# Degree and weighted column sums moved to single-row matmuls, with the last group's low-half count adds handed to the Pool engine

A Trainium2 kernel in raw Bass, reviewed for correctness before it was run.

## The reference

~~~python
import numpy as np
import jax
import jax.numpy as jnp
def _softmax(x, axis=-1):
    return jax.nn.softmax(x, axis=axis)
def _gelu(x):
    return jax.nn.gelu(x, approximate=True)
def _silu(x):
    return jax.nn.silu(x)
def _sigmoid(x):
    return jax.nn.sigmoid(x)
def _layernorm(x, axis=-1, eps=1e-05):
    m = jnp.mean(x, axis=axis, keepdims=True)
    v = jnp.var(x, axis=axis, keepdims=True)
    return (x - m) / jnp.sqrt(v + eps)
def _scatter_add(tgt, idx, src, axis=0):
    return tgt.at[idx].add(src)
def _segment_sum(src, seg, n):
    return jax.ops.segment_sum(src, seg, n)
kernel_name = 'mk_gnn_ffn_d1_gnn_r16_bedea1'
def setup_inputs(seed: int=0):
    np.random.seed(seed)
    _w = jnp.asarray
    def _rec_inputs():
        import jax
        import jax.numpy as jnp
        _gk = jax.random.key(seed)
        x = -0.0003019 + 1 * jax.random.normal(jax.random.fold_in(_gk, 1), (625, 1024), jnp.float32)
        src = jax.random.randint(jax.random.fold_in(_gk, 2), (10000,), 0, 625, jnp.int32)
        dst = jax.random.randint(jax.random.fold_in(_gk, 3), (10000,), 0, 625, jnp.int32)
        _o = jnp.argsort(dst, stable=True)
        src = src[_o]
        dst = dst[_o]
        return (x, src, dst)
    x, src, dst = _rec_inputs()
    def _L0_gnn_setup():
        import jax, jax.numpy as jnp
        import numpy as np
        N = 1250
        E = 20000
        D_IN = 1024
        D_OUT = 1024
        key = jax.random.key(seed)
        k1, k2, k3, k4 = jax.random.split(key, 4)
        x = jax.random.normal(k1, (N, D_IN), dtype=jnp.float32)
        edge_index = jax.random.randint(k2, (2, E), 0, N, dtype=jnp.int64)
        W = jax.random.normal(k3, (D_OUT, D_IN), dtype=jnp.float32) * (1.0 / np.sqrt(D_IN))
        b = jax.random.normal(k4, (D_OUT,), dtype=jnp.float32) * 0.01
        return {'x': x, 'edge_index': edge_index, 'W': W, 'b': b}
    _L0_gnn_all = _L0_gnn_setup()
    _L0_gnn_in = {k: v for k, v in _L0_gnn_all.items() if k in ('W', 'b')}
    del _L0_gnn_all
    def _L0_ffn_setup():
        import jax, jax.numpy as jnp
        import numpy as np
        B, S, D = (2, 128, 1024)
        E, K, H = (8, 4, 1024)
        SH = 2 * H
        def _silu(x):
            return x * jax.nn.sigmoid(x)
        def _swiglu(x, w1, b1, w2, b2):
            return _silu(x @ w1 + b1) * (x @ w2 + b2)
        def _moe(x, gate_w, exp_w1, exp_w3, exp_w2, sh_w1, sh_w3, sh_w2):
            b, s, d = x.shape
            t = b * s
            xt = x.reshape(t, d)
            scores = jax.nn.softmax(xt @ gate_w.T, axis=-1)
            topv, topi = jax.lax.top_k(scores, K)
            topv = topv / jnp.sum(topv, axis=-1, keepdims=True)
            combine = jnp.zeros((t, E), xt.dtype).at[jnp.arange(t)[:, None], topi].set(topv)
            g = _silu(jnp.einsum('td,edh->eth', xt, exp_w1))
            u = jnp.einsum('td,edh->eth', xt, exp_w3)
            yexp = jnp.einsum('eth,ehd->etd', g * u, exp_w2)
            routed = jnp.einsum('te,etd->td', combine, yexp)
            shared = _silu(xt @ sh_w1) * (xt @ sh_w3) @ sh_w2
            return (routed + shared).reshape(b, s, d)
        key = jax.random.key(seed)
        ks = jax.random.split(key, 24)
        f = lambda k, shape: jax.random.normal(k, shape, dtype=jnp.float32) * 0.02
        return {'x': jax.random.normal(ks[0], (B, S, D), dtype=jnp.float32), 'lin0_w': f(ks[1], (D, D)), 'lin0_b': f(ks[2], (D,)), 'swi1_w1': f(ks[3], (D, D)), 'swi1_b1': f(ks[4], (D,)), 'swi1_w2': f(ks[5], (D, D)), 'swi1_b2': f(ks[6], (D,)), 'gate_w': f(ks[7], (E, D)), 'exp_w1': f(ks[8], (E, D, H)), 'exp_w3': f(ks[9], (E, D, H)), 'exp_w2': f(ks[10], (E, H, D)), 'sh_w1': f(ks[11], (D, SH)), 'sh_w3': f(ks[12], (D, SH)), 'sh_w2': f(ks[13], (SH, D)), 'lin1_w': f(ks[14], (D, D)), 'lin1_b': f(ks[15], (D,)), 'swi2_w1': f(ks[16], (D, D)), 'swi2_b1': f(ks[17], (D,)), 'swi2_w2': f(ks[18], (D, D)), 'swi2_b2': f(ks[19], (D,))}
    _L0_ffn_all = _L0_ffn_setup()
    _L0_ffn_in = {k: v for k, v in _L0_ffn_all.items() if k in ('lin0_w', 'lin0_b', 'swi1_w1', 'swi1_b1', 'swi1_w2', 'swi1_b2', 'gate_w', 'exp_w1', 'exp_w3', 'exp_w2', 'sh_w1', 'sh_w3', 'sh_w2', 'lin1_w', 'lin1_b', 'swi2_w1', 'swi2_b1', 'swi2_w2', 'swi2_b2')}
    del _L0_ffn_all
    return {'x': x, 'src': src, 'dst': dst, 'L0_gnn_W': _L0_gnn_in['W'], 'L0_gnn_b': _L0_gnn_in['b'], 'L0_ffn_lin0_w': _L0_ffn_in['lin0_w'], 'L0_ffn_lin0_b': _L0_ffn_in['lin0_b'], 'L0_ffn_swi1_w1': _L0_ffn_in['swi1_w1'], 'L0_ffn_swi1_b1': _L0_ffn_in['swi1_b1'], 'L0_ffn_swi1_w2': _L0_ffn_in['swi1_w2'], 'L0_ffn_swi1_b2': _L0_ffn_in['swi1_b2'], 'L0_ffn_gate_w': _L0_ffn_in['gate_w'], 'L0_ffn_exp_w1': _L0_ffn_in['exp_w1'], 'L0_ffn_exp_w3': _L0_ffn_in['exp_w3'], 'L0_ffn_exp_w2': _L0_ffn_in['exp_w2'], 'L0_ffn_sh_w1': _L0_ffn_in['sh_w1'], 'L0_ffn_sh_w3': _L0_ffn_in['sh_w3'], 'L0_ffn_sh_w2': _L0_ffn_in['sh_w2'], 'L0_ffn_lin1_w': _L0_ffn_in['lin1_w'], 'L0_ffn_lin1_b': _L0_ffn_in['lin1_b'], 'L0_ffn_swi2_w1': _L0_ffn_in['swi2_w1'], 'L0_ffn_swi2_b1': _L0_ffn_in['swi2_b1'], 'L0_ffn_swi2_w2': _L0_ffn_in['swi2_w2'], 'L0_ffn_swi2_b2': _L0_ffn_in['swi2_b2']}
def reference(x, src, dst, L0_gnn_W, L0_gnn_b, L0_ffn_lin0_w, L0_ffn_lin0_b, L0_ffn_swi1_w1, L0_ffn_swi1_b1, L0_ffn_swi1_w2, L0_ffn_swi1_b2, L0_ffn_gate_w, L0_ffn_exp_w1, L0_ffn_exp_w3, L0_ffn_exp_w2, L0_ffn_sh_w1, L0_ffn_sh_w3, L0_ffn_sh_w2, L0_ffn_lin1_w, L0_ffn_lin1_b, L0_ffn_swi2_w1, L0_ffn_swi2_b1, L0_ffn_swi2_w2, L0_ffn_swi2_b2):
    import jax
    import jax.numpy as jnp
    def _L0_gnn_ref(x, edge_index, W, b):
        import jax, jax.numpy as jnp
        import numpy as np
        N = 1250
        E = 20000
        D_IN = 1024
        D_OUT = 1024
        num_nodes = x.shape[0]
        self_idx = jnp.arange(num_nodes, dtype=edge_index.dtype)
        ei = jnp.concatenate([edge_index, jnp.stack([self_idx, self_idx], axis=0)], axis=1)
        row, col = (ei[0], ei[1])
        h = jnp.einsum('nd,od->no', x, W) + b
        deg = jnp.zeros((num_nodes,), dtype=h.dtype).at[row].add(1.0)
        deg_inv_sqrt = deg ** (-0.5)
        norm = deg_inv_sqrt[row] * deg_inv_sqrt[col]
        msg = norm[:, None] * h[col]
        out = jax.ops.segment_sum(msg, row, num_segments=num_nodes)
        return out
    def _L0_ffn_ref(x, lin0_w, lin0_b, swi1_w1, swi1_b1, swi1_w2, swi1_b2, gate_w, exp_w1, exp_w3, exp_w2, sh_w1, sh_w3, sh_w2, lin1_w, lin1_b, swi2_w1, swi2_b1, swi2_w2, swi2_b2):
        import jax, jax.numpy as jnp
        import numpy as np
        B, S, D = (2, 128, 1024)
        E, K, H = (8, 4, 1024)
        SH = 2 * H
        def _silu(x):
            return x * jax.nn.sigmoid(x)
        def _swiglu(x, w1, b1, w2, b2):
            return _silu(x @ w1 + b1) * (x @ w2 + b2)
        def _moe(x, gate_w, exp_w1, exp_w3, exp_w2, sh_w1, sh_w3, sh_w2):
            b, s, d = x.shape
            t = b * s
            xt = x.reshape(t, d)
            scores = jax.nn.softmax(xt @ gate_w.T, axis=-1)
            topv, topi = jax.lax.top_k(scores, K)
            topv = topv / jnp.sum(topv, axis=-1, keepdims=True)
            combine = jnp.zeros((t, E), xt.dtype).at[jnp.arange(t)[:, None], topi].set(topv)
            g = _silu(jnp.einsum('td,edh->eth', xt, exp_w1))
            u = jnp.einsum('td,edh->eth', xt, exp_w3)
            yexp = jnp.einsum('eth,ehd->etd', g * u, exp_w2)
            routed = jnp.einsum('te,etd->td', combine, yexp)
            shared = _silu(xt @ sh_w1) * (xt @ sh_w3) @ sh_w2
            return (routed + shared).reshape(b, s, d)
        h = x @ lin0_w + lin0_b
        h = _swiglu(h, swi1_w1, swi1_b1, swi1_w2, swi1_b2)
        h = _moe(h, gate_w, exp_w1, exp_w3, exp_w2, sh_w1, sh_w3, sh_w2)
        h = h @ lin1_w + lin1_b
        h = _swiglu(h, swi2_w1, swi2_b1, swi2_w2, swi2_b2)
        return h
    edge_index = jnp.stack([src, dst])
    x = x + _L0_gnn_ref(_layernorm(x, axis=-1), edge_index, L0_gnn_W, L0_gnn_b)
    x = x + _L0_ffn_ref(_layernorm(x, axis=-1)[None], L0_ffn_lin0_w, L0_ffn_lin0_b, L0_ffn_swi1_w1, L0_ffn_swi1_b1, L0_ffn_swi1_w2, L0_ffn_swi1_b2, L0_ffn_gate_w, L0_ffn_exp_w1, L0_ffn_exp_w3, L0_ffn_exp_w2, L0_ffn_sh_w1, L0_ffn_sh_w3, L0_ffn_sh_w2, L0_ffn_lin1_w, L0_ffn_lin1_b, L0_ffn_swi2_w1, L0_ffn_swi2_b1, L0_ffn_swi2_w2, L0_ffn_swi2_b2)[0]
    return x
_drawn_inputs = setup_inputs
def setup_inputs(seed=0):
    import zlib
    import numpy as np
    out = dict(_drawn_inputs(seed))
    spreads = {}
    factors = {}
    for name, (base, spread) in spreads.items():
        noise = np.random.default_rng([zlib.crc32(name.encode()), seed]).standard_normal(out[name].shape)
        drawn = base * np.exp(spread * noise) if base else spread * noise
        out[name] = jnp.asarray(drawn.astype(out[name].dtype))
    for name, factor in factors.items():
        out[name] = (out[name] * factor).astype(out[name].dtype)
    return out
~~~

## The kernel before

This version passed the check below.

Parts that the change does not touch are left out, as marked.

~~~python
import concourse.bass as bass
from concourse import mybir
from contextlib import ExitStack
T = 625
D = 1024
EDGES = 10000
EXPERTS = 8
TOP = 4
P = 128
KC = D // P
TT = 125
NT = T // TT
HT = 314
TP = 2 * HT
EC = EDGES // TT
GROUPS = (32, 32, 16)
CAP = 344
WIDTHS = (CAP - 48, CAP - 32, CAP - 24, CAP - 16, CAP)
SLOT_TILES = [(0, P), (P, P), (2 * P, CAP - 2 * P)]
RING = 4
OV_SLOTS = P
OV_ROUNDS = -(-(T - CAP) // OV_SLOTS)
OV_ALL = OV_ROUNDS * OV_SLOTS
UNITS_UP = 2 * KC
UNITS_EXPERT = 3 * KC
U_GNN = 0
U_LIN0 = U_GNN + KC
U_SWI1 = U_LIN0 + KC
U_SHA = U_SWI1 + UNITS_UP
U_EXP = U_SHA + UNITS_EXPERT
U_SHB = U_EXP + EXPERTS * UNITS_EXPERT
U_LIN1 = U_SHB + UNITS_EXPERT
U_SWI2 = U_LIN1 + KC
UNITS = U_SWI2 + UNITS_UP
B_LIN0, B_S1A, B_S1B, B_LIN1, B_S2A, B_S2B = range(6)
def build(nc, x, src, dst, gnn_b, biases, gate, stream, out):
# ... lines 37 to 42 left out
    ALU = mybir.AluOpType
    ACT = mybir.ActivationFunctionType
    AX = mybir.AxisListType
    h_rows_dram = nc.dram_tensor("h_rows_dram", (T, D), f32).ap()
    y_dram = nc.dram_tensor("y_dram", (EXPERTS * CAP, D), f32).ap()
    ov_dram = nc.dram_tensor("ov_dram", (EXPERTS * OV_ALL, D), f32).ap()
    x1_dram = nc.dram_tensor("x1_dram", (T, D), f32).ap()
    ctx = ExitStack()
    with ctx:
        def sb(name, shape, dt):
            return ctx.enter_context(nc.sbuf_tensor(name, shape, dt))
        def sem(name):
            return ctx.enter_context(nc.semaphore(name))
# ... lines 56 to 95 left out
        acc = ctx.enter_context(nc.psum_tensor("acc", [P, 8, 512], f32))
        TPB = 4
# ... lines 98 to 113 left out
        OHR = 4
        oh_dst = scratch16[:, 0:OHR * 626].rearrange("p (s w) -> p s w", w=626)
        oh_src = scratch16[:, OHR * 626:OHR * 626 + OHR * HT].rearrange("p (s w) -> p s w", w=HT)
        onehot = yr.bitcast(f16)[:, 0:2 * NT * CAP].rearrange("p (e i c) -> p e i c", e=2, i=NT)
        iota = yr.bitcast(f16)[:, 3776:3776 + TP]
        tri = yr.bitcast(f16)[:, 4416:4416 + TT]
        full16 = yr.bitcast(f16)[:, 4544:4544 + P]
        lower = yr[:, 2336:2336 + 64].rearrange("p (e j) -> p e j", j=EXPERTS)
        cmp_gt = yr[:, 2400:2400 + 320].rearrange("p (i e j) -> p i e j", i=NT, e=EXPERTS)
        cmp_eq = yr[:, 2720:2720 + 320].rearrange("p (i e j) -> p i e j", i=NT, e=EXPERTS)
        pw = prod[:, :, :].rearrange("p s w -> p (s w)")
        dst_f = pw[:, 0:EC]
        src_f = pw[:, EC:2 * EC]
        src_m = pw[:, 2 * EC:3 * EC]
        src_v = pw[:, 3 * EC:4 * EC]
        idx_i = pw[:, 4 * EC:6 * EC].bitcast(i32)
        upper_i = [silu[:, 0:HT].bitcast(i32), pw[:, 6 * EC:6 * EC + HT].bitcast(i32)]
        lower_c = silu[:, HT:2 * HT]
        zeros = pw[:, 800:800 + HT // 2].bitcast(bf16)
        gnn_bb = yr[:, 0:D]
        def acc_dense(s):
            return acc[:, 2 * s:2 * s + 2, 0:HT]
        def halves(t):
            return t.rearrange("p (h n) -> p h n", h=2)
        def back_slot(k):
            return grow[0:TT, k, :] if k < 3 else yrow[0:TT, 0, :]
        def sum_slot(i):
            return yrow[0:TT, 1 + i % 2, :]
        def count_bank(g, i):
            return (NT * g + i) % 8
        def ysum(m):
            return rows[:, :, :].rearrange("p i d -> p (i d)")[:, m * TP:(m + 1) * TP]
        raw_loaded = [sem(f"raw_loaded{s}") for s in range(RING)]
        hi_split = sem("hi_split")
        lo_split = sem("lo_split")
        unit_done = sem("unit_done")
        const_ready = sem("const_ready")
        ident_zero = sem("ident_zero")
        tri_set = sem("tri_set")
        idx_loaded = sem("idx_loaded")
        x_loaded = sem("x_loaded")
        small_loaded = sem("small_loaded")
        onehot_ready = sem("onehot_ready")
        onehot_used = sem("onehot_used")
        counts_done = sem("counts_done")
        counts_read = sem("counts_read")
        banks_read = sem("banks_read")
        gnn_b_loaded = sem("gnn_b_loaded")
        counts_hi = sem("counts_hi")
        counts_lo = sem("counts_lo")
        deg_done = sem("deg_done")
        deg_root = sem("deg_root")
        dis_ready = sem("dis_ready")
        sums_done = sem("sums_done")
        act_chain = sem("act_chain")
        squares_ready = sem("squares_ready")
        var_ready = sem("var_ready")
        shift_ready = sem("shift_ready")
        root_ready = sem("root_ready")
        xn_ready = sem("xn_ready")
        xs_hi_ready = sem("xs_hi_ready")
        xs_lo_ready = sem("xs_lo_ready")
# ... lines 176 to 250 left out
        OVS = RING - 1
# ... lines 252 to 283 left out
        def _(sp):
# ... lines 285 to 290 left out
            with sp.Fori(1, UNITS // RING) as g:
                for s in range(RING):
                    sp.wait_ge(hi_split, g * RING + (s + 1 - RING))
                    sp.wait_ge(lo_split, g * RING + (s + 1 - RING))
                    sp.dma_start(raw[:, s, :],
                                 stream[bass.ds(g * RING + s, 1), :, :].rearrange("u p n -> (u p) n")
                                 ).then_inc(raw_loaded[s], 16)
        def arrived(eng, u, off):
            s = off % RING
            if isinstance(u, int):
                eng.wait_ge(raw_loaded[s], 16 * ((u + off) // RING + 1))
                if u + off >= RING:
                    eng.wait_ge(unit_done, u + off - RING + 1)
            else:
                eng.wait_ge(raw_loaded[s], u * (16 // RING) + 16 * (off // RING + 1))
                eng.wait_ge(unit_done, u + (off - RING + 1))
            return s
        def split_hi(u, off):
            s = arrived(nc.scalar, u, off)
            nc.scalar.activation(w_hi[:, s, :], raw[:, s, :], ACT.Copy).then_inc(hi_split, 1)
        def split_lo(u, off):
            s = arrived(nc.gpsimd, u, off)
# ... lines 313 to 319 left out
        def _(pool):
            pool.iota(iota[:, :], [[1, TP]], base=0, channel_multiplier=0,
                      allow_small_or_imprecise_dtypes=True).then_inc(const_ready, 1)
            pool.iota(tok_id[:, :], [[TT, NT]], base=0, channel_multiplier=1,
                      allow_small_or_imprecise_dtypes=True).then_inc(const_ready, 1)
            pool.memset(zeros[:, :], 0.0).then_inc(const_ready, 1)
            pool.memset(ones[:, :], 1.0).then_inc(const_ready, 1)
            pool.memset(ident[:, :], 0.0).then_inc(ident_zero, 1)
            pool.wait_ge(ident_zero, 1)
            pool.affine_select(out=ident[:, :], in_=ident[:, :], compare_op=ALU.not_equal, fill=1.0, base=0,
                               pattern=[[-1, P]], channel_multiplier=1).then_inc(const_ready, 1)
            pool.memset(slot_tok[:, :], 0).then_inc(const_ready, 1)
            for o in range(3):
                split_lo(0, o)
            for m in range(KC):
                split_lo(U_GNN, m + 3)
            pool.wait_ge(counts_done, 3)
            pool.memset(tri[0:TT, :], 1.0).then_inc(tri_set, 1)
            pool.memset(full16[:, :], 1.0).then_inc(tri_set, 1)
            pool.memset(lower[:, :, :], 1.0).then_inc(tri_set, 1)
            pool.wait_ge(tri_set, 3)
            pool.affine_select(out=tri[0:TT, :], in_=tri[0:TT, :], compare_op=ALU.is_gt, fill=0.0, base=0,
                               pattern=[[1, TT]], channel_multiplier=-1).then_inc(tri_set, 1)
            pool.affine_select(out=lower[:, :, :], in_=lower[:, :, :], compare_op=ALU.is_gt, fill=0.0,
                               base=0, pattern=[[1, EXPERTS], [-1, EXPERTS]],
                               channel_multiplier=0).then_inc(tri_set, 1)
            for u in range(U_LIN0, U_SHA):
                split_lo(u // RING * RING, u % RING + 3)
            def gather(e):
                pool.tensor_copy(now_tok[:, :], slot_tok[:, bass.ds(3 * e, 3)]).then_inc(now_ready, 1)
                pool.wait_ge(h_saved, 16)
# ... lines 351 to 429 left out
        def _(act):
# ... lines 431 to 435 left out
                                     accum_out=sums[0:TT, 0, i:i + 1])
            ins.then_inc(act_chain, 1)
            act.wait_ge(act_chain, 1)
            for i in range(NT):
                ins = act.activation(xs_hi[0:TT, i, :], rows[0:TT, i, :], ACT.Square, bias=sums[0:TT, 0, i:i + 1],
                                     accum_out=sums[0:TT, 1, i:i + 1])
            ins.then_inc(squares_ready, 1)
            act.wait_ge(var_ready, 1)
            act.activation(rstd[0:TT, :], mv[0:TT, :, 1], ACT.Sqrt).then_inc(root_ready, 1)
            act.wait_ge(shift_ready, 1)
            for i in range(NT):
                act.activation(rows[0:TT, i, :], rows[0:TT, i, :], ACT.Identity, scale=rstd[0:TT, i:i + 1],
                               bias=sums[0:TT, 2, i:i + 1]).then_inc(xn_ready, 1)
            for i in range(NT):
                act.wait_ge(counts_read, i + 1)
                act.activation(c_hi[0:TT, i, :], counts[0:TT, i, :], ACT.Copy).then_inc(counts_hi, 1)
            act.dma_start(gnn_bb[0:TT, :], gnn_b.partition_broadcast(TT)).then_inc(gnn_b_loaded, 16)
            act.wait_ge(deg_done, 1)
            act.activation(dis[0:TT, :], acc[0:TT, 0, 0:NT], ACT.Sqrt).then_inc(deg_root, 1)
            act.wait_ge(dis_ready, 1)
            act.wait_ge(xn_ready, NT)
            for i in range(NT):
                act.activation(xs_hi[0:TT, i, :], rows[0:TT, i, :], ACT.Copy,
                               scale=dis[0:TT, i:i + 1]).then_inc(xs_hi_ready, 1)
            act.wait_ge(xs_lo_ready, NT)
            act.dma_start(rows[0:TT, :, :], x.rearrange("(i p) d -> p i d", p=TT)).then_inc(x_again, 16)
            for m in range(KC):
                act.wait_ge(z_done, m + 1)
                act.activation(halves(b_hi[:, m, :]), acc_dense(m % 2), ACT.Copy).then_inc(z_hi, 1)
            for m in range(KC):
                split_hi(U_GNN, m + 3)
                act.wait_ge(unit_done, U_GNN + m + 1)
                if m >= 2:
                    act.wait_ge(gnn_tp, m - 1)
                act.activation(halves(prod[:, m % 2, :]), acc_dense(m % 2), ACT.Copy).then_inc(gnn_copy, 1)
            act.wait_ge(ln_var, 1)
            act.activation(rstd[0:TT, :], mv[0:TT, :, 1], ACT.Sqrt).then_inc(ln_root, 1)
            for i in range(NT):
                for q in range(2):
                    act.wait_ge(ln_tp, 2 * i + q + 1)
                    act.activation(a_hi[:, 4 * q:4 * q + 4, i * TT:(i + 1) * TT],
                                   acc[:, TPB + (2 * i + q) % 4, 0:500].rearrange("p (k t) -> p k t", k=4),
                                   ACT.Copy).then_inc(ln_hi, 1)
            act.wait_ge(gnn_x1, KC)
            act.dma_start(x1_dram.rearrange("(i p) d -> p i d", p=TT), rows[0:TT, :, :]).then_inc(x1_saved, 16)
# ... lines 481 to 488 left out
            def gated_pair(st, m, o_hi, b, last=False):
# ... lines 490 to 494 left out
                kw = {} if b is None else {"bias": bias[:, b, m:m + 1]}
                act.activation(halves(silu[:, :]), acc_dense(0), ACT.Silu, **kw).then_inc(st.silu, 1)
                if st.base + 2 * m + 4 < UNITS:
                    split_hi(st.base, 2 * m + 4)
                if o_hi is not None:
                    act.wait_ge(st.prod, m + 1)
                    act.activation(o_hi[:, m, :], prod[:, m % 2, :], ACT.Copy).then_inc(st.hi, 1)
            linear_hi(lin0, b_hi, B_LIN0)
            act.wait_ge(gate_loaded, 16)
            act.activation(gate_hi, gate_raw, ACT.Copy).then_inc(gate_split, 1)
            for m in range(KC):
                gated_pair(swi1, m, a_hi, B_S1A)
# ... lines 507 to 513 left out
            def expert_in_hi(e, m):
                act.wait_ge(xe_tp, e * KC + (m + 1))
                act.activation(e_hi[:, m, :], acc[:, TPB + 2 + m % 2, 0:CAP], ACT.Copy).then_inc(xe_hi, 1)
            for m in range(KC):
                split_hi(U_SHA + UNITS_UP, m + 3)
                act.wait_ge(unit_done, U_SHA + UNITS_UP + m + 1)
                if m == 0:
                    act.wait_ge(h_saved, 16)
                act.activation(halves(ysum(m)), acc_dense(m % 2), ACT.Copy).then_inc(sha_y, 1)
                expert_in_hi(0, m)
            def expert(e, nxt):
                base = e * UNITS_EXPERT + U_EXP
                for m in range(KC):
                    split_hi(base, 2 * m + 3)
                    act.wait_ge(unit_done, base + (2 * m + 1))
                    if m >= 1:
                        act.wait_ge(exp.prod, e * KC + m)
                    act.activation(silu[:, 0:CAP], acc[:, 2 * m % 4, 0:CAP], ACT.Silu).then_inc(exp.silu, 1)
                    split_hi(base, 2 * m + 4)
                    act.wait_ge(exp.prod, e * KC + (m + 1))
                    act.activation(g_hi[:, m, :], prod[:, m % 2, 0:CAP], ACT.Copy).then_inc(exp.hi, 1)
                for m in range(KC):
                    split_hi(base, UNITS_UP + m + 3)
                    act.wait_ge(unit_done, base + (UNITS_UP + m + 1))
                    if m >= 2:
                        act.wait_ge(y_tp, e * KC + (m - 1))
                    act.activation(prod[:, m % 2, 0:CAP], acc[:, m % 4, 0:CAP], ACT.Copy).then_inc(yt_copied, 1)
                    if nxt:
                        expert_in_hi(e + 1, m)
# ... lines 543 to 545 left out
            with act.If(fullest(act) > CAP):
                act.wait_ge(y_tp, EXPERTS * KC)
                with act.Fori(0, OV_ROUNDS) as c:
                    with act.Fori(0, EXPERTS) as e:
                        n = c * EXPERTS + e
                        def load_unit(j, count):
                            act.dma_start(ov_raw, stream[bass.ds(e * UNITS_EXPERT + U_EXP + j, 1), :, :]
                                          .rearrange("u p n -> (u p) n")).then_inc(ov_loaded, 16)
                            act.wait_ge(ov_loaded, count * 16 + 16)
                            act.activation(w_hi[:, OVS, :], ov_raw, ACT.Copy).then_inc(ov_hi, 1)
                            act.wait_ge(ov_unit, count + 1)
                        act.wait_ge(ov_xt, n + 1)
                        for q in range(2):
                            act.activation(e_hi[:, 4 * q:4 * q + 4, 0:OV_SLOTS],
                                           acc[:, TPB + 1 + q, :].rearrange("p (k t) -> p k t", k=4),
                                           ACT.Copy).then_inc(ov_xhi, 1)
                        with act.Fori(0, KC) as m:
                            load_unit(m * 2, n * UNITS_EXPERT + m * 2)
                            load_unit(m * 2 + 1, n * UNITS_EXPERT + m * 2 + 1)
                            act.activation(silu[:, 0:OV_SLOTS], acc[:, 0, 0:OV_SLOTS], ACT.Silu).then_inc(ov_silu, 1)
                            act.wait_ge(ov_prod, n * KC + m + 1)
                            act.activation(g_hi[:, bass.ds(m, 1), 0:OV_SLOTS].rearrange("p m t -> p (m t)"),
                                           prod[:, 0, 0:OV_SLOTS], ACT.Copy).then_inc(ov_ghi, 1)
                        with act.Fori(0, KC) as m:
                            load_unit(m + UNITS_UP, n * UNITS_EXPERT + m + UNITS_UP)
                            act.activation(prod[:, 1, 0:OV_SLOTS], acc[:, 0, 0:OV_SLOTS], ACT.Copy).then_inc(ov_yt, 1)
                act.wait_ge(ov_added, 2 * NT)
            for m in range(KC):
                gated_pair(shb, m, b_hi, None)
            for m in range(KC):
                split_hi(U_SHB + UNITS_UP, m + 3)
                act.wait_ge(shb_sum, m + 1)
                act.activation(a_hi[:, m, :], prod[:, m % 2, :], ACT.Copy).then_inc(shb_dhi, 1)
            act.dma_start(rows[0:TT, :, :], x1_dram.rearrange("(i p) d -> p i d", p=TT)).then_inc(x1_back, 16)
            linear_hi(lin1, b_hi, B_LIN1)
# ... lines 581 to 593 left out
        def _(dve):
# ... lines 595 to 606 left out
            def onehots(j, s):
                dve.tensor_scalar(oh_dst[0:TT, s, 0:T], iota[0:TT, 0:T], dst_f[0:TT, j], None, ALU.is_equal)
                dve.tensor_scalar(oh_src[0:TT, s, :], iota[0:TT, 0:HT], src_m[0:TT, j], src_v[0:TT, j],
                                  ALU.is_equal, ALU.mult).then_inc(onehot_ready, 1)
            def iteration(it):
                for s in range(OHR):
# ... lines 613 to 618 left out
                        onehots(bass.ds(it * OHR + s, 1), s)
            def decode(g, i):
                if i == 0:
                    dve.wait_ge(counts_done, g + 1)
                v = acc[0:TT, count_bank(g, i), 0:HT]
                upper = upper_i[i % 2][0:TT, :]
                low, high = counts[0:TT, i, 0:HT], counts[0:TT, i, HT:TP]
                link(dve.tensor_scalar(upper, v, 1.0 / 4096, -0.5 + 2.0 ** -13, ALU.mult, ALU.add))
                if g == 0:
                    dve.scalar_tensor_tensor(out=low, in0=upper, scalar=-4096.0, in1=v,
                                             op0=ALU.mult, op1=ALU.add).then_inc(banks_read, 1)
                    link(dve.tensor_copy(high, upper))
                    own = counts[0:TT, i, i * TT:(i + 1) * TT]
                    link(dve.tensor_tensor(own, own, ident[0:TT, 0:TT], ALU.add))
                else:
                    dve.scalar_tensor_tensor(out=lower_c[0:TT, :], in0=upper, scalar=-4096.0,
                                             in1=v, op0=ALU.mult, op1=ALU.add).then_inc(banks_read, 1)
                    dve.wait_ge(banks_read, NT * g + i + 1)
                    dve.tensor_tensor(low, low, lower_c[0:TT, :], ALU.add)
                    last = dve.tensor_tensor(high, high, upper, ALU.add)
                    if g == len(GROUPS) - 1:
                        last.then_inc(counts_read, 1)
                    else:
                        link(last)
            iteration(0)
            with dve.Fori(1, GROUPS[0] // OHR) as it:
                iteration(it)
            at = GROUPS[0] // OHR
            for g in range(1, len(GROUPS)):
                iteration(at)
                decode(g - 1, 0)
                decode(g - 1, 1)
                for i in range(2, NT):
                    iteration(at + i - 1)
                    decode(g - 1, i)
                done, at = at + NT - 1, at + GROUPS[g] // OHR
                if g == 1:
                    dve.wait_ge(squares_ready, 1)
                    dve.tensor_scalar(mv[0:TT, :, 1], sums[0:TT, 1, :], 1.0 / D, 1e-5, ALU.mult,
                                      ALU.add).then_inc(var_ready, 1)
                if done < at:
                    with dve.Fori(done, at) as it:
                        iteration(it)
                if g == 1:
                    dve.wait_ge(root_ready, 1)
                    link(dve.reciprocal(rstd[0:TT, :], rstd[0:TT, :]))
                    dve.tensor_tensor(sums[0:TT, 2, :], sums[0:TT, 0, :], rstd[0:TT, :],
                                      ALU.mult).then_inc(shift_ready, 1)
            for i in range(NT):
                decode(len(GROUPS) - 1, i)
            for i in range(NT):
                dve.wait_ge(counts_hi, i + 1)
                dve.tensor_tensor(c_lo[0:TT, i, :], counts[0:TT, i, :], c_hi[0:TT, i, :].bitcast(f32),
                                  ALU.subtract).then_inc(counts_lo, 1)
            dve.wait_ge(deg_root, 1)
            dve.reciprocal(dis[0:TT, :], dis[0:TT, :]).then_inc(dis_ready, 1)
            dve.wait_ge(dis_ready, 1)
            for i in range(NT):
                dve.wait_ge(xs_hi_ready, i + 1)
                dve.scalar_tensor_tensor(out=xs_lo[0:TT, i, :], in0=rows[0:TT, i, :], scalar=dis[0:TT, i:i + 1],
                                         in1=xs_hi[0:TT, i, :].bitcast(f32), op0=ALU.mult,
                                         op1=ALU.subtract).then_inc(xs_lo_ready, 1)
            dve.wait_ge(sums_done, 1)
            link(dve.tensor_tensor(brow[0:TT, :], acc[0:TT, 7, 0:NT], dis[0:TT, :], ALU.mult))
            for m in range(KC):
                dve.wait_ge(z_hi, m + 1)
                dve.tensor_tensor(halves(b_lo[:, m, :]), acc_dense(m % 2), halves(b_hi[:, m, :].bitcast(f32)),
                                  ALU.subtract).then_inc(z_lo, 1)
                if m == 2:
                    dve.wait_ge(x_again, 16)
                    dve.wait_ge(gnn_b_loaded, 16)
                if 2 <= m < 2 + NT:
                    r = rows[0:TT, m - 2, :]
                    last = dve.scalar_tensor_tensor(out=r, in0=gnn_bb[0:TT, :], scalar=brow[0:TT, m - 2:m - 1],
                                                    in1=r, op0=ALU.mult, op1=ALU.add)
                    if m == 1 + NT:
                        link(last)
            dve.wait_ge(z_done, KC)
            dve.memset(a_hi[:, :, T:TP].bitcast(f32), 0.0).then_inc(pads_zero, 1)
            dve.memset(a_lo[:, :, T:TP].bitcast(f32), 0.0).then_inc(pads_zero, 1)
            def tp_tokens(pair, i):
                b = TPB + 2 * pair + (i == 4)
                return acc[0:TT, b, (i % 4) * P:(i % 4) * P + P]
            last_stat = [None]
# ... lines 703 to 719 left out
            link(a)
            dve.tensor_scalar(mv[0:TT, :, 1], mv[0:TT, :, 1], 1e-5, None, ALU.add).then_inc(ln_var, 1)
            dve.wait_ge(ln_root, 1)
            link(dve.reciprocal(rstd[0:TT, :], rstd[0:TT, :]))
# ... lines 724 to 730 left out
            for i in range(NT):
                if i >= 3:
                    dve.wait_ge(ln_tp, 2 * (i - 2))
                dve.tensor_scalar(grow[0:TT, i % 3, :], rows[0:TT, i, :], mv[0:TT, i, 0:1], rstd[0:TT, i:i + 1],
                                  ALU.subtract, ALU.mult).then_inc(ln_rows, 1)
                if i >= 1:
                    ln_low(i - 1)
            ln_low(NT - 1)
            def linear_lo(st, o_hi, o_lo, b):
                for m in range(KC):
                    dve.wait_ge(st.hi, m + 1)
                    dve.scalar_tensor_tensor(out=halves(o_lo[:, m, :]), in0=acc_dense(m % 2),
                                             scalar=bias[:, b, m:m + 1], in1=halves(o_hi[:, m, :].bitcast(f32)),
                                             op0=ALU.add, op1=ALU.subtract).then_inc(st.lo, 1)
            def gated_pair(st, m, o_hi, o_lo, b, tp=None):
                dve.wait_ge(unit_done, st.base + 2 * m + 2)
                dve.wait_ge(st.silu, m + 1)
                if tp is not None and m >= 2:
                    dve.wait_ge(tp, m - 1)
                if b is None:
                    dve.tensor_tensor(halves(prod[:, m % 2, :]), acc_dense(1), halves(silu[:, :]),
                                      ALU.mult).then_inc(st.prod, 1)
                else:
                    dve.scalar_tensor_tensor(out=halves(prod[:, m % 2, :]), in0=acc_dense(1),
                                             scalar=bias[:, b, m:m + 1], in1=halves(silu[:, :]),
                                             op0=ALU.add, op1=ALU.mult).then_inc(st.prod, 1)
                if o_lo is not None:
                    dve.wait_ge(st.hi, m + 1)
# ... lines 759 to 871 left out
            def expert(e, nxt, prev=True):
                base = e * UNITS_EXPERT + U_EXP
                for m in range(KC):
                    dve.wait_ge(unit_done, base + (2 * m + 2))
                    dve.wait_ge(exp.silu, e * KC + (m + 1))
                    dve.tensor_tensor(prod[:, m % 2, 0:CAP], acc[:, (2 * m + 1) % 4, 0:CAP], silu[:, 0:CAP],
                                      ALU.mult).then_inc(exp.prod, 1)
                    dve.wait_ge(exp.hi, e * KC + (m + 1))
                    dve.tensor_tensor(g_lo[:, m, :], prod[:, m % 2, 0:CAP], g_hi[:, m, :].bitcast(f32),
# ... lines 881 to 893 left out
            def add_back(i):
                for k in range(TOP):
                    dve.wait_ge(back[k], 16 * (i + 1))
                    w = top_w[0:TT, k, i:i + 1]
                    if k == 0:
                        if i >= 2:
                            dve.wait_ge(sum_tp, 2 * (i - 1))
                        dve.tensor_scalar(sum_slot(i), back_slot(k), w, None, ALU.mult).then_inc(back_used, 1)
                    else:
                        dve.wait_ge(back_used, TOP * i + k)
                        dve.scalar_tensor_tensor(out=sum_slot(i), in0=back_slot(k), scalar=w,
                                                 in1=sum_slot(i), op0=ALU.mult,
                                                 op1=ALU.add).then_inc(back_used, 1)
            ys = rows[:, :, :].rearrange("p i d -> p (i d)")[:, 0:KC * TP].rearrange("p (k t) -> p k t", t=TP)
            def add_tile(i):
                for q in range(2):
                    dve.wait_ge(sum_tp, 2 * i + q + 1)
                    add_to_sum(TPB + q, i, q, sum_used)
            def add_to_sum(bank, i, q, done):
                y = ys[:, 4 * q:4 * q + 4, i * TT:(i + 1) * TT]
                return dve.tensor_tensor(y, y, acc[:, bank, 0:4 * TT].rearrange("p (k t) -> p k t", t=TT),
                                         ALU.add).then_inc(done, 1)
            with dve.If(fullest(dve) > CAP):
                main_chain = chain[:]
                chain[:] = [ov_chain, 0]
                dve.wait_ge(ov_ready, 1)
                with dve.Fori(0, OV_ROUNDS) as c:
                    with dve.Fori(0, EXPERTS) as e:
# ... lines 922 to 939 left out
                        with dve.Fori(0, KC) as m:
# ... lines 941 to 944 left out
                            dve.tensor_tensor(prod[:, 0, 0:OV_SLOTS], acc[:, 1, 0:OV_SLOTS], silu[:, 0:OV_SLOTS],
                                              ALU.mult).then_inc(ov_prod, 1)
                            dve.wait_ge(ov_ghi, n * KC + m + 1)
                            at = [t[:, bass.ds(m, 1), 0:OV_SLOTS].rearrange("p m t -> p (m t)")
# ... lines 949 to 965 left out
                for n in range(NT * TOP):
# ... lines 967 to 969 left out
                    if k == 0:
                        dve.tensor_scalar(ov_out[0:TT, :], ov_in[0:TT, :], w, None, ALU.mult).then_inc(ov_used, 1)
                    else:
                        dve.wait_ge(ov_used, n)
                        dve.scalar_tensor_tensor(out=ov_out[0:TT, :], in0=ov_in[0:TT, :], scalar=w,
                                                 in1=ov_out[0:TT, :], op0=ALU.mult, op1=ALU.add).then_inc(ov_used, 1)
                    if k == TOP - 1:
                        for q in range(2):
# ... lines 978 to 987 left out
            for m in range(KC):
# ... lines 989 to 991 left out
                dve.tensor_tensor(halves(prod[:, m % 2, :]), acc_dense(m % 2), halves(ysum(m)),
                                  ALU.add).then_inc(shb_sum, 1)
                dve.wait_ge(shb_dhi, m + 1)
                dve.tensor_tensor(a_lo[:, m, :], prod[:, m % 2, :], a_hi[:, m, :].bitcast(f32),
                                  ALU.subtract).then_inc(shb_dlo, 1)
            linear_lo(lin1, b_hi, b_lo, B_LIN1)
            def out_rows(m):
# ... lines 999 to 1003 left out
                r = rows[0:TT, 4, m * P:(m + 1) * P]
                dve.tensor_tensor(r, tp_tokens(m % 2, 4), r, ALU.add).then_inc(o_rows, 1)
            for m in range(KC):
                gated_pair(swi2, m, None, None, B_S2B, o_tp)
# ... lines 1008 to 1011 left out
        def _(pe):
            pe.wait_ge(const_ready, 6)
            n0 = 0
            for g, chunks in enumerate(GROUPS):
                outs = [acc[0:TT, count_bank(g, i), 0:HT] for i in range(NT)]
                for i in range(NT):
                    if NT * g + i >= 8:
                        pe.wait_ge(banks_read, NT * g + i - 7)
                    pe.matmul(outs[i], zeros[0:TT, 0:TT], zeros[0:TT, 0:HT], start=True, stop=False)
                with pe.Fori(n0 // OHR, (n0 + chunks) // OHR) as it:
                    for s in range(OHR):
                        pe.wait_ge(onehot_ready, it * OHR + (s + 1))
                        for i in range(NT):
                            last = pe.matmul(outs[i], oh_dst[0:TT, s, i * TT:(i + 1) * TT],
                                             oh_src[0:TT, s, :], start=False, stop=False)
                        last.then_inc(onehot_used, 1)
                for i in range(NT):
                    last = pe.matmul(outs[i], zeros[0:TT, 0:TT], zeros[0:TT, 0:HT], start=False, stop=True)
                last.then_inc(counts_done, 1)
                n0 += chunks
            def column_sums(bank, rhs, done):
                for r in range(NT):
                    for i in range(NT):
                        last = pe.matmul(acc[0:TT, bank, r:r + 1], counts[0:TT, i, r * TT:(r + 1) * TT], rhs(i),
                                         start=(i == 0), stop=(i == NT - 1))
                last.then_inc(done, 1)
            pe.wait_ge(counts_read, NT)
            column_sums(0, lambda i: ones[0:TT, 0:1], deg_done)
            pe.wait_ge(dis_ready, 1)
            column_sums(7, lambda i: dis[0:TT, i:i + 1], sums_done)
            def products(outs, hi, lo, x_hi, x_lo, first, last):
                for w, xs_ in ((hi, x_hi), (hi, x_lo), (lo, x_hi)):
                    for h, o in enumerate(outs):
                        ins = pe.matmul(o, w, xs_[h], start=(first and w is hi and xs_ is x_hi),
                                        stop=(last and w is lo))
                return ins
            for m in range(KC):
                if m >= 2:
                    pe.wait_ge(z_lo, m - 1)
                outs = [acc[:, 2 * (m % 2) + h, 0:HT] for h in range(2)]
                for i in range(NT):
                    if m == 0:
                        pe.wait_ge(counts_lo, i + 1)
                        pe.wait_ge(xs_lo_ready, i + 1)
                    c = [[cc[0:TT, i, h * HT:(h + 1) * HT] for h in range(2)] for cc in (c_hi, c_lo)]
                    last = products(outs, xs_hi[0:TT, i, m * P:(m + 1) * P], xs_lo[0:TT, i, m * P:(m + 1) * P],
                                    c[0], c[1], i == 0, i == NT - 1)
                last.then_inc(z_done, 1)
            def unit(u, off, x_hi, x_lo, banks, width, ready=None):
                s = off % RING
                if isinstance(u, int):
                    pe.wait_ge(hi_split, u + off + 1)
                    pe.wait_ge(lo_split, u + off + 1)
                else:
                    pe.wait_ge(hi_split, u + (off + 1))
                    pe.wait_ge(lo_split, u + (off + 1))
                outs = [acc[:, b, 0:width] for b in banks]
                for k in range(KC):
                    if ready is not None:
                        ready(k)
                    xx = [[t[:, k, h * width:(h + 1) * width] for h in range(len(banks))] for t in (x_hi, x_lo)]
                    last = products(outs, w_hi[:, s, k * P:(k + 1) * P], w_lo[:, s, k * P:(k + 1) * P],
                                    xx[0], xx[1], k == 0, k == KC - 1)
                last.then_inc(unit_done, 1)
            def dense(u, off, x_hi, x_lo, ready=None):
                unit(u, off, x_hi, x_lo, (2 * (off % 2), 2 * (off % 2) + 1), HT, ready)
            def both(hi, lo):
# ... lines 1079 to 1081 left out
                return ready
            def to_rows(src_t, pair, done):
                for i in range(NT):
                    b = TPB + 2 * pair + (i == 4)
                    last = pe.transpose(acc[0:TT, b, (i % 4) * P:(i % 4) * P + P],
                                        src_t[:, i * TT:(i + 1) * TT], ident[:, :])
                last.then_inc(done, 1)
            def gnn_turn(m):
                pe.wait_ge(gnn_copy, m + 1)
# ... lines 1091 to 1124 left out
            def gated(st, x_hi, x_lo, first_ready, after=None, freed=None):
                for m in range(KC):
                    if m >= 1:
                        pe.wait_ge(st.silu, m)
                    elif freed is not None:
                        freed()
# ... lines 1131 to 1138 left out
            pe.wait_ge(pads_zero, 2)
            linear(lin0, a_hi, a_lo, None, lambda: pe.wait_ge(gnn_copy, KC))
            def h_turn(m):
                pe.wait_ge(swi1.prod, m + 1)
# ... lines 1143 to 1145 left out
            gated(swi1, b_hi, b_lo, both(lin0.hi, lin0.lo), lambda m: h_turn(m - 1) if m >= 1 else None,
                  lambda: pe.wait_ge(lin0.lo, KC - 1))
            h_turn(KC - 1)
            def sha_extra(m):
# ... lines 1150 to 1198 left out
            for m in range(KC):
                if m >= 2:
                    pe.wait_ge(sha_y, m - 1)
                elif m == 0:
                    pe.wait_ge(sha.silu, KC)
                else:
                    pe.wait_ge(sha.prod, KC)
# ... lines 1206 to 1337 left out
def kernel(**inputs):
# ... lines 1339 to 1370 left out
    aps = {n: nc.dram_tensor(n + "_dram", a.shape, mybir.dt.from_np(a.dtype), kind="ExternalInput").ap()
           for n, a in arrays.items()}
    out = nc.dram_tensor("out_dram", (T, D), mybir.dt.float32, kind="ExternalOutput").ap()
# ... lines 1374 to 1377 left out
~~~

## The change

The change shortens the graph-layer prologue. In the last count group the addition of the low half moves from the Vector engine to the Pool engine, using two alternating `lower_c` buffers so that the two engines overlap. The column sums of `counts` become accumulating matmuls with a one-column weight. ScalarE copies the resulting row to SBUF, and five small transposes turn it into the per-partition layout. The sums for the bias term are turned only after the first `z` block, and `brow` is computed later to match.

~~~diff
--- before.py
+++ after.py
@@ -127,9 +127,10 @@
         src_m = pw[:, 2 * EC:3 * EC]
         src_v = pw[:, 3 * EC:4 * EC]
         idx_i = pw[:, 4 * EC:6 * EC].bitcast(i32)
         upper_i = [silu[:, 0:HT].bitcast(i32), pw[:, 6 * EC:6 * EC + HT].bitcast(i32)]
-        lower_c = silu[:, HT:2 * HT]
+        lower_c = [silu[:, HT:2 * HT], yr[:, 2400:2400 + HT]]
+        sum_row = silu[0:1, :]
         zeros = pw[:, 800:800 + HT // 2].bitcast(bf16)
         gnn_bb = yr[:, 0:D]
         def acc_dense(s):
             return acc[:, 2 * s:2 * s + 2, 0:HT]
@@ -156,8 +157,12 @@
         onehot_ready = sem("onehot_ready")
         onehot_used = sem("onehot_used")
         counts_done = sem("counts_done")
         counts_read = sem("counts_read")
+        low_added = sem("low_added")
+        deg_row = sem("deg_row")
+        sums_row = sem("sums_row")
+        row_copied = sem("row_copied")
         banks_read = sem("banks_read")
         gnn_b_loaded = sem("gnn_b_loaded")
         counts_hi = sem("counts_hi")
         counts_lo = sem("counts_lo")
@@ -331,8 +336,13 @@
             pool.memset(slot_tok[:, :], 0).then_inc(const_ready, 1)
             for o in range(3):
                 split_lo(0, o)
             for m in range(KC):
+                if m == RING - 3:
+                    for i in range(NT):
+                        pool.wait_ge(banks_read, NT * (len(GROUPS) - 1) + i + 1)
+                        low = counts[0:TT, i, 0:HT]
+                        pool.tensor_tensor(low, low, lower_c[i % 2][0:TT, :], ALU.add).then_inc(low_added, 1)
                 split_lo(U_GNN, m + 3)
             pool.wait_ge(counts_done, 3)
             pool.memset(tri[0:TT, :], 1.0).then_inc(tri_set, 1)
             pool.memset(full16[:, :], 1.0).then_inc(tri_set, 1)
@@ -447,17 +457,22 @@
                 act.activation(rows[0:TT, i, :], rows[0:TT, i, :], ACT.Identity, scale=rstd[0:TT, i:i + 1],
                                bias=sums[0:TT, 2, i:i + 1]).then_inc(xn_ready, 1)
             for i in range(NT):
                 act.wait_ge(counts_read, i + 1)
+                act.wait_ge(low_added, i + 1)
                 act.activation(c_hi[0:TT, i, :], counts[0:TT, i, :], ACT.Copy).then_inc(counts_hi, 1)
             act.dma_start(gnn_bb[0:TT, :], gnn_b.partition_broadcast(TT)).then_inc(gnn_b_loaded, 16)
+            act.wait_ge(deg_row, 1)
+            act.activation(halves(sum_row), acc[0:1, 0:2, 0:HT], ACT.Copy).then_inc(row_copied, 1)
             act.wait_ge(deg_done, 1)
-            act.activation(dis[0:TT, :], acc[0:TT, 0, 0:NT], ACT.Sqrt).then_inc(deg_root, 1)
+            act.activation(dis[0:TT, :], acc[0:TT, 7, 0:NT], ACT.Sqrt).then_inc(deg_root, 1)
             act.wait_ge(dis_ready, 1)
             act.wait_ge(xn_ready, NT)
             for i in range(NT):
                 act.activation(xs_hi[0:TT, i, :], rows[0:TT, i, :], ACT.Copy,
                                scale=dis[0:TT, i:i + 1]).then_inc(xs_hi_ready, 1)
+            act.wait_ge(sums_row, 1)
+            act.activation(halves(sum_row), acc[0:1, 4:6, 0:HT], ACT.Copy).then_inc(row_copied, 1)
             act.wait_ge(xs_lo_ready, NT)
             act.dma_start(rows[0:TT, :, :], x.rearrange("(i p) d -> p i d", p=TT)).then_inc(x_again, 16)
             for m in range(KC):
                 act.wait_ge(z_done, m + 1)
@@ -630,17 +645,18 @@
                     link(dve.tensor_copy(high, upper))
                     own = counts[0:TT, i, i * TT:(i + 1) * TT]
                     link(dve.tensor_tensor(own, own, ident[0:TT, 0:TT], ALU.add))
                 else:
-                    dve.scalar_tensor_tensor(out=lower_c[0:TT, :], in0=upper, scalar=-4096.0,
+                    if g == len(GROUPS) - 1 and i >= 2:
+                        dve.wait_ge(low_added, i - 1)
+                    dve.scalar_tensor_tensor(out=lower_c[i % 2][0:TT, :], in0=upper, scalar=-4096.0,
                                              in1=v, op0=ALU.mult, op1=ALU.add).then_inc(banks_read, 1)
-                    dve.wait_ge(banks_read, NT * g + i + 1)
-                    dve.tensor_tensor(low, low, lower_c[0:TT, :], ALU.add)
-                    last = dve.tensor_tensor(high, high, upper, ALU.add)
                     if g == len(GROUPS) - 1:
-                        last.then_inc(counts_read, 1)
+                        dve.tensor_tensor(high, high, upper, ALU.add).then_inc(counts_read, 1)
                     else:
-                        link(last)
+                        dve.wait_ge(banks_read, NT * g + i + 1)
+                        dve.tensor_tensor(low, low, lower_c[i % 2][0:TT, :], ALU.add)
+                        link(dve.tensor_tensor(high, high, upper, ALU.add))
             iteration(0)
             with dve.Fori(1, GROUPS[0] // OHR) as it:
                 iteration(it)
             at = GROUPS[0] // OHR
@@ -677,14 +693,15 @@
                 dve.wait_ge(xs_hi_ready, i + 1)
                 dve.scalar_tensor_tensor(out=xs_lo[0:TT, i, :], in0=rows[0:TT, i, :], scalar=dis[0:TT, i:i + 1],
                                          in1=xs_hi[0:TT, i, :].bitcast(f32), op0=ALU.mult,
                                          op1=ALU.subtract).then_inc(xs_lo_ready, 1)
-            dve.wait_ge(sums_done, 1)
-            link(dve.tensor_tensor(brow[0:TT, :], acc[0:TT, 7, 0:NT], dis[0:TT, :], ALU.mult))
             for m in range(KC):
                 dve.wait_ge(z_hi, m + 1)
                 dve.tensor_tensor(halves(b_lo[:, m, :]), acc_dense(m % 2), halves(b_hi[:, m, :].bitcast(f32)),
                                   ALU.subtract).then_inc(z_lo, 1)
+                if m == 1:
+                    dve.wait_ge(sums_done, 1)
+                    link(dve.tensor_tensor(brow[0:TT, :], acc[0:TT, 7, NT:2 * NT], dis[0:TT, :], ALU.mult))
                 if m == 2:
                     dve.wait_ge(x_again, 16)
                     dve.wait_ge(gnn_b_loaded, 16)
                 if 2 <= m < 2 + NT:
@@ -1028,18 +1045,29 @@
                 for i in range(NT):
                     last = pe.matmul(outs[i], zeros[0:TT, 0:TT], zeros[0:TT, 0:HT], start=False, stop=True)
                 last.then_inc(counts_done, 1)
                 n0 += chunks
-            def column_sums(bank, rhs, done):
+            def column_sums(bank, weight, i):
+                for h in range(2):
+                    last = pe.matmul(acc[0:1, bank + h, 0:HT], weight, counts[0:TT, i, h * HT:(h + 1) * HT],
+                                     start=(i == 0), stop=(i == NT - 1))
+                return last
+            def turn_row(col, done):
                 for r in range(NT):
-                    for i in range(NT):
-                        last = pe.matmul(acc[0:TT, bank, r:r + 1], counts[0:TT, i, r * TT:(r + 1) * TT], rhs(i),
-                                         start=(i == 0), stop=(i == NT - 1))
+                    last = pe.transpose(acc[0:TT, 7, col + r:col + r + 1], sum_row[:, r * TT:(r + 1) * TT],
+                                        ident[0:1, 0:1])
                 last.then_inc(done, 1)
-            pe.wait_ge(counts_read, NT)
-            column_sums(0, lambda i: ones[0:TT, 0:1], deg_done)
+            for i in range(NT):
+                pe.wait_ge(counts_read, i + 1)
+                pe.wait_ge(low_added, i + 1)
+                last = column_sums(0, ones[0:TT, 0:1], i)
+            last.then_inc(deg_row, 1)
+            pe.wait_ge(row_copied, 1)
+            turn_row(0, deg_done)
             pe.wait_ge(dis_ready, 1)
-            column_sums(7, lambda i: dis[0:TT, i:i + 1], sums_done)
+            for i in range(NT):
+                last = column_sums(4, dis[0:TT, i:i + 1], i)
+            last.then_inc(sums_row, 1)
             def products(outs, hi, lo, x_hi, x_lo, first, last):
                 for w, xs_ in ((hi, x_hi), (hi, x_lo), (lo, x_hi)):
                     for h, o in enumerate(outs):
                         ins = pe.matmul(o, w, xs_[h], start=(first and w is hi and xs_ is x_hi),
@@ -1056,8 +1084,11 @@
                     c = [[cc[0:TT, i, h * HT:(h + 1) * HT] for h in range(2)] for cc in (c_hi, c_lo)]
                     last = products(outs, xs_hi[0:TT, i, m * P:(m + 1) * P], xs_lo[0:TT, i, m * P:(m + 1) * P],
                                     c[0], c[1], i == 0, i == NT - 1)
                 last.then_inc(z_done, 1)
+                if m == 0:
+                    pe.wait_ge(row_copied, 2)
+                    turn_row(NT, sums_done)
             def unit(u, off, x_hi, x_lo, banks, width, ready=None):
                 s = off % RING
                 if isinstance(u, int):
                     pe.wait_ge(hi_split, u + off + 1)
~~~

## The check

The check is the build for the chip, then a run in the instruction-level simulator with its race detector on. The run must end, and the outputs must be finite and agree with the reference within bounds. The ways it can end:

A. it passes
B. a data race: two accesses to the same memory (SBUF, PSUM or DRAM) that nothing orders, a PSUM bank conflict among them
C. a semaphore race: a wait that different increments can meet, or an increment or clear that is not ordered with a wait and can change what the wait sees
D. deadlock or hang: instructions wait on each other for ever, whether the build finds the cycle, the simulator stops, or the run times out
E. NaN or inf turns up in an output or on the way
F. wrong values: finite, but they differ from the reference by more than the check allows
G. a read of memory that was never written or still holds another tile's data, or an access out of bounds
H. the build refuses the kernel: no space, an operand or instruction that the hardware rules do not allow, or a check of the builder such as low-precision accumulation
I. the chip stops the program with an error

## The review, before the run

**Order of work on Pool (least trusted).** `low_added` is raised only inside Pool's loop, under `if m == RING - 3`. With `RING = 4` that is m = 1. Pool therefore runs `split_lo(0, 0..2)`, then `split_lo(U_GNN, 3)` at m = 0, and only then the five adds.

In `arrived`, offset 3 needs no `unit_done`, because `u + off >= RING` is false. The first offset that needs it is 4, so this placement respects that limit.

The other input of `split_lo` is `w_hi`. Its body is left out, but the PE uses hi·x_hi + hi·x_lo + lo·x_hi, so lo must be raw minus hi. Unit 3 then needs `hi_split >= 4`.

ACT's side:
- Its later calls are `split_hi(U_GNN, m + 3)`, which start at unit 3. Only units 0..2 can have been split in the omitted opening lines, giving `hi_split = 3`.
- The fourth increment comes after the loop on `act.wait_ge(z_done, m + 1)`, which needs all eight z blocks.
- Before that, ACT must pass the new `act.wait_ge(low_added, i + 1)`.

With numbers:
- Pool waits for `hi_split >= 4` (it is 3), with `low_added = 0`.
- ACT waits for `low_added >= 1` at i = 0.
- PE waits for `low_added >= 1` before the first `column_sums`.
- DVE passes `decode(2, 0)` and `decode(2, 1)`, then stops at `dve.wait_ge(low_added, i - 1)` with i = 2.
- SP cannot help. `raw` slot 3 is already loaded, and what is missing is ACT's copy.

This cycle has no way out. The old code had Pool wait at the same place harmlessly, because nothing upstream depended on Pool's lines after that wait. Placing the adds at m = 0, before the split of unit 3, would break the cycle. The one escape is a `split_lo` that does not read `w_hi`, which the arithmetic makes very unlikely.

**`lower_c` reuse.** DVE writes buffer i%2 and Pool reads it after `banks_read >= 11 + i`. DVE rewrites it at i + 2 after `low_added >= i + 1`. In group 1 DVE still waits on its own `banks_read`. Safe.

**`lower_c[1]` placement.** It covers `yr` columns 2400..2713. `iota` ends at 2202 and `lower` ends at 2400. The later `cmp_gt` overlaps it. Safe as far as shown.

**`sum_row` on `silu`.** It overlaps `upper_i[0]` and `lower_c[0]`. ACT writes it after `deg_row`, which follows `counts_read >= 5` and `low_added >= 5`. The second write follows `deg_done`, so the first transposes have read it. Safe.

**PSUM banks.** Degree rows use banks 0 and 1, last read by `decode(1, 3)` and `decode(1, 4)`, both before `counts_read`. Weighted rows use banks 4 and 5, last read in group 2. z for m = 0 starts on banks 0 and 1 after `row_copied >= 1`. Bank 7 columns 5..9 are written after ACT's read of columns 0..4, through `dis_ready`. Safe.

**The later waits.** `row_copied` reaches 2 after `sums_row`, which PE raises before z. DVE needs `sums_done` at m = 1, and PE raises it right after z block 0. PE at m = 2 needs only `z_lo >= 1`. No cycle here.

**Shapes and dtypes.** The matmul output is [1, 314] in one bank. The transpose takes [1, 125] with a 1×1 identity to [125, 1], all fp32. `halves(sum_row)` matches `acc[0:1, 0:2, 0:HT]`. Columns 625..627 of `counts` are written zeros.

**Numerics.** The degree sums are small integers, exact in fp32. The weighted sums differ only in rounding.

**Pool rules.** The adds touch SBUF only, and each lane works in place on its own partitions.

Chances: A 5%, B 3%, C 1%, D 87%, E 0.5%, F 1%, G 1%, H 1%, I 0.5%.

Forecast: D

## The result

The version deadlocked.

~~~text
DeadlockException: Deadlock detected!
simulate(): machine quiescent with 23 timeline(s) still parked — deadlock:
  core 0 I-1271: parked on SemWait { wait: SyncWait { sync_type: semaphore, id: 117, ant_name: Some("low_added"), wait_mode: sem_ge_imm, wait_value: Some(1), wait_reg: None }, receive_overhead_ns: 8 }
  core 0 I-1273: parked on DeviceAcquire { device: Engine { engine: Activation, component: WAIT_STAGE }, role: OTHER, parts: DeviceParts { mask: 65535, mode: 0 } }
  core 0 I-132: parked on SemWait { wait: SyncWait { sync_type: semaphore, id: 104, ant_name: Some("hi_split"), wait_mode: sem_ge_imm, wait_value: Some(4), wait_reg: None }, receive_overhead_ns: 35 }
  core 0 I-134: parked on DeviceAcquire { device: Engine { engine: Pool, component: WAIT_STAGE }, role: OTHER, parts: DeviceParts { mask: 65535, mode: 0 } }
  core 0 I-136: parked on DeviceAcquire { device: Engine { engine: Pool, component: WAIT_STAGE }, role: OTHER, parts: DeviceParts { mask: 65535, mode: 0 } }
  core 0 I-138: parked on DeviceAcquire { device: Engine { engine: Pool, component: WAIT_STAGE }, role: OTHER, parts: DeviceParts { mask: 65535, mode: 0 } }
  core 0 I-140: parked on DeviceAcquire { device: Engine { engine: Pool, component: WAIT_STAGE }, role: OTHER, parts: DeviceParts { mask: 65535, mode: 0 } }
  core 0 I-142: parked on DeviceAcquire { device: Engine { engine: Pool, component: WAIT_STAGE }, role: OTHER, parts: DeviceParts { mask: 65535, mode: 0 } }
  core 0 I-145: parked on DeviceAcquire { device: Engine { engine: Pool, component: WAIT_STAGE }, role: OTHER, parts: DeviceParts { mask: 65535, mode: 0 } }
  core 0 I-2839: parked on SemWait { wait: SyncWait { sync_type: semaphore, id: 117, ant_name: Some("low_added"), wait_mode: sem_ge_imm, wait_value: Some(1), wait_reg: None }, receive_overhead_ns: 7 }
  core 0 I-2840: parked on DeviceAcquire { device: Engine { engine: DVE, component: WAIT_STAGE }, role: OTHER, parts: DeviceParts { mask: 65535, mode: 0 } }
  core 0 I-2841: parked on DeviceAcquire { device: Engine { engine: DVE, component: WAIT_STAGE }, role: OTHER, parts: DeviceParts { mask: 65535, mode: 0 } }
  core 0 I-2843: parked on DeviceAcquire { device: Engine { engine: DVE, component: WAIT_STAGE }, role: OTHER, parts: DeviceParts { mask: 65535, mode: 0 } }
  core 0 I-4301: parked on DeviceAcquire { device: Engine { engine: PE, component: WAIT_STAGE }, role: OTHER, parts: DeviceParts { mask: 65535, mode: 0 } }
[cut]
~~~

## The repair

A later version passed the same check. Against the failing version:

~~~diff
--- before.py
+++ after.py
@@ -330,24 +330,23 @@
             pool.memset(zeros[:, :], 0.0).then_inc(const_ready, 1)
             pool.memset(ones[:, :], 1.0).then_inc(const_ready, 1)
             pool.memset(ident[:, :], 0.0).then_inc(ident_zero, 1)
             pool.wait_ge(ident_zero, 1)
             pool.affine_select(out=ident[:, :], in_=ident[:, :], compare_op=ALU.not_equal, fill=1.0, base=0,
                                pattern=[[-1, P]], channel_multiplier=1).then_inc(const_ready, 1)
             pool.memset(slot_tok[:, :], 0).then_inc(const_ready, 1)
             for o in range(3):
                 split_lo(0, o)
-            for m in range(KC):
-                if m == RING - 3:
-                    for i in range(NT):
-                        pool.wait_ge(banks_read, NT * (len(GROUPS) - 1) + i + 1)
-                        low = counts[0:TT, i, 0:HT]
-                        pool.tensor_tensor(low, low, lower_c[i % 2][0:TT, :], ALU.add).then_inc(low_added, 1)
+            for i in range(NT):
+                pool.wait_ge(banks_read, NT * (len(GROUPS) - 1) + i + 1)
+                low = counts[0:TT, i, 0:HT]
+                pool.tensor_tensor(low, low, lower_c[i % 2][0:TT, :], ALU.add).then_inc(low_added, 1)
+            for m in range(KC):
                 split_lo(U_GNN, m + 3)
             pool.wait_ge(counts_done, 3)
             pool.memset(tri[0:TT, :], 1.0).then_inc(tri_set, 1)
             pool.memset(full16[:, :], 1.0).then_inc(tri_set, 1)
             pool.memset(lower[:, :, :], 1.0).then_inc(tri_set, 1)
             pool.wait_ge(tri_set, 3)
             pool.affine_select(out=tri[0:TT, :], in_=tri[0:TT, :], compare_op=ALU.is_gt, fill=0.0, base=0,
                                pattern=[[1, TT]], channel_multiplier=-1).then_inc(tri_set, 1)
             pool.affine_select(out=lower[:, :, :], in_=lower[:, :, :], compare_op=ALU.is_gt, fill=0.0,
~~~

## Why

The fault is where the new Pool work sits. The adds that raise `low_added` stand in Pool's loop over m under `if m == RING - 3:`. With `RING = 4` that is m = 1, so `split_lo(U_GNN, m + 3)` for m = 0, which is unit 3, comes first in Pool's program.

Most of the body of `split_lo` is left out, but the tool supplies its wait. I-132 is parked on `hi_split` with `wait_value: Some(4)`, and the six instructions printed next are parked on Pool's wait stage. Four is the count for the fourth unit, index 3.

Order in the code:

- Pool: `split_lo(0, 0..2)`, then unit 3 with its wait for `hi_split` at 4, then the five adds that raise `low_added`.
- ACT: in the `c_hi` loop, `act.wait_ge(low_added, i + 1)`. Then the degree row, the `xs_hi` loop and the z loop. Only after these comes `split_hi(U_GNN, m + 3)`, which at m = 0 is the fourth `hi_split` increment.

Each engine holds its increment behind its own wait. Pool waits for the fourth `hi_split`, which ACT issues below its wait for `low_added`. ACT waits for the first `low_added`, which Pool issues below its wait for `hi_split`. So `hi_split` stays under 4 and `low_added` stays at 0.

The message shows both sides. I-1271 is parked on `low_added` at 1, next to an instruction parked on the Activation wait stage. I-2839 is parked on the same value next to DVE instructions.

The DVE wait fits `dve.wait_ge(low_added, i - 1)` at i = 2 of the last group. By then `banks_read` has reached 12, so Pool's first two adds could have run if Pool had come to them. PE's new loop also waits for `low_added` at 1. The printed part shows PE only as queued, and the rest is cut, so its semaphore is inferred from the code.

DVE and PE are victims. The two-engine cycle of Pool and ACT is complete without them.

The version before used the same `split_lo` order and passed. Pool could stand at unit 3 because, in the code shown, nothing ACT needed before its fourth split came from a later Pool line.

The repair takes the loop of five adds out of the m loop and puts it directly after `for o in range(3): split_lo(0, o)`. Pool's first wait there is now `banks_read` at 11, which DVE raises without any `low_added`. The adds and the decode then alternate: `banks_read` at 11 and 12, `low_added` at 1, decode of i = 2, and so on to 15 and 5. ACT's `c_hi` loop finishes, its later lines run, and the fourth `hi_split` arrives for Pool's unit 3.

This cures the cycle and does not merely silence the check: no wait was dropped or lowered, and only the order on Pool changed. The only diff lines that matter are the move itself and the removal of the `if`. The add, its operands and its increments are the same.

The rest of the change has nothing to do with the deadlock: the two `lower_c` buffers, `sum_row`, the one-row column sums, the transposes into bank 7 and the later `brow`. All of it stands in the version that passed.

The evidence does not show the rest of `split_lo` after its `arrived` call, or ACT's opening splits. That ACT had split exactly three units there follows from the later offsets and agrees with the wait for 4.

## On a chip

A chip would be expected to hang too: the cycle lies in the program order of Pool and ACT, and no timing can supply the missing increments. The Trainium skill's TensorE page describes the ACT and GPSIMD queues as strict FIFO, and its page on debugging hangs lists an unsatisfiable set of semaphore waits as a cause. No chip run is shown.

## The review in hindsight

The review was right, in both letter and cause. The deciding step was to list Pool's program up to the adds and find unit 3 in front of them, and then to ask who raises the fourth `hi_split`: "Unit 3 then needs `hi_split >= 4`". It located that increment in ACT's code below the new `low_added` wait.

Its numbers match the tool: Pool on `hi_split` at 4, ACT on `low_added` at 1, and DVE on `low_added` at 1 after two decodes. It also did not stop at the condition the placement does satisfy, that offset 3 needs no `unit_done`.

The wait on `hi_split` sat in a left-out body. The review derived it from lo being raw minus hi and said what would undo the argument, which was the right way to carry an unseen line. Its remark that placing the adds before the split of unit 3 would break the cycle is the repair that later passed.

## What to carry to other kernels

When work with a new semaphore is put on an in-order engine, list every wait that stands before it in that engine's program, and for each one find the line that raises it. If that line stands after a wait for the new semaphore on its own engine, and only increments behind the listed wait can meet that one, the two engines deadlock. A wait that was harmless before may become fatal once other engines depend on something behind it. Check all the waits in front of the new work, including those inside helpers, and not only the ones at the chosen spot.
